# Initial weight loads moved from the Activation queue to SP, and one one-hot product of the routing step moved from VectorE to GpSimd with its own semaphore

A Trainium2 kernel in raw Bass, reviewed for correctness before it was run.

## The reference

~~~python
import numpy as np
import jax
import jax.numpy as jnp
def _softmax(x, axis=-1):
    return jax.nn.softmax(x, axis=axis)
def _gelu(x):
    return jax.nn.gelu(x, approximate=True)
def _silu(x):
    return jax.nn.silu(x)
def _sigmoid(x):
    return jax.nn.sigmoid(x)
def _layernorm(x, axis=-1, eps=1e-05):
    m = jnp.mean(x, axis=axis, keepdims=True)
    v = jnp.var(x, axis=axis, keepdims=True)
    return (x - m) / jnp.sqrt(v + eps)
def _scatter_add(tgt, idx, src, axis=0):
    return tgt.at[idx].add(src)
def _segment_sum(src, seg, n):
    return jax.ops.segment_sum(src, seg, n)
kernel_name = 'mk_seq_preln_d1_jaxref_r4_13ca23'
def setup_inputs(seed: int=0):
    np.random.seed(seed)
    _w = jnp.asarray
    def _L0_attn_setup():
        import jax, jax.numpy as jnp
        import numpy as np
        EMBED = 256
        EXPAND = 128
        B, T = (4, 512)
        PI = 3.141592653589793
        EPS = 1e-05
        def _gla_scan(q, k, v, g):
            Bq, Tq, H, Dk = q.shape
            Dv = v.shape[-1]
            scale = Dk ** (-0.5)
            def step(S, inp):
                qt, kt, vt, gt = inp
                S = S * jnp.exp(gt)[..., None] + kt[..., None] * vt[..., None, :]
                o = jnp.einsum('bhk,bhkv->bhv', qt * scale, S)
                return (S, o)
            S0 = jnp.zeros((Bq, H, Dk, Dv), q.dtype)
            seq = tuple((jnp.moveaxis(a, 1, 0) for a in (q, k, v, g)))
            _, out = jax.lax.scan(step, S0, seq)
            return jnp.moveaxis(out, 0, 1)
        key = jax.random.key(seed)
        ks = jax.random.split(key, 8)
        std = 0.02
        return {'x': jax.random.normal(ks[0], (B, T, EMBED), jnp.float32), 'wq': jax.random.normal(ks[1], (EMBED, EMBED), jnp.float32) * std, 'wk': jax.random.normal(ks[2], (EMBED, EMBED), jnp.float32) * std, 'wv': jax.random.normal(ks[3], (EMBED, EMBED), jnp.float32) * std, 'wo': jax.random.normal(ks[4], (EMBED, EMBED), jnp.float32) * std, 'wg1': jax.random.normal(ks[5], (EMBED, EXPAND), jnp.float32) * std, 'wg2': jax.random.normal(ks[6], (EXPAND, EMBED), jnp.float32) * std, 'norm_w': jnp.ones((EMBED,), jnp.float32)}
    _L0_attn_in = _L0_attn_setup()
    def _L0_ffn_setup():
        import jax, jax.numpy as jnp
        import numpy as np
        E, D, F = (8, 256, 1024)
        B, S = (4, 512)
        def _layernorm(x, g, b, eps=1e-05):
            mu = jnp.mean(x, axis=-1, keepdims=True)
            var = jnp.var(x, axis=-1, keepdims=True)
            return (x - mu) * jax.lax.rsqrt(var + eps) * g + b
        key = jax.random.key(seed)
        ks = jax.random.split(key, 5)
        return {'input_features': jax.random.normal(ks[0], (B, S, D), jnp.float32), 'centroids': jax.random.normal(ks[1], (E, D), jnp.float32) * 0.1, 'ln_g': jnp.ones((E, D), jnp.float32), 'ln_b': jnp.zeros((E, D), jnp.float32), 'w1': jax.random.normal(ks[2], (E, F, D), jnp.float32) * (1.0 / np.sqrt(D).astype(np.float32)), 'b1': jnp.zeros((E, F), jnp.float32), 'w2': jax.random.normal(ks[3], (E, D, F), jnp.float32) * (1.0 / np.sqrt(F).astype(np.float32)), 'b2': jnp.zeros((E, D), jnp.float32)}
    _L0_ffn_in = _L0_ffn_setup()
    _d = {'L0_attn_x': _L0_attn_in['x'], 'L0_attn_wq': _L0_attn_in['wq'], 'L0_attn_wk': _L0_attn_in['wk'], 'L0_attn_wv': _L0_attn_in['wv'], 'L0_attn_wo': _L0_attn_in['wo'], 'L0_attn_wg1': _L0_attn_in['wg1'], 'L0_attn_wg2': _L0_attn_in['wg2'], 'L0_attn_norm_w': _L0_attn_in['norm_w'], 'L0_ffn_centroids': _L0_ffn_in['centroids'], 'L0_ffn_ln_g': _L0_ffn_in['ln_g'], 'L0_ffn_ln_b': _L0_ffn_in['ln_b'], 'L0_ffn_w1': _L0_ffn_in['w1'], 'L0_ffn_b1': _L0_ffn_in['b1'], 'L0_ffn_w2': _L0_ffn_in['w2'], 'L0_ffn_b2': _L0_ffn_in['b2']}
    _x0 = _d['L0_attn_x']
    _d['L0_attn_x'] = jax.random.normal(jax.random.fold_in(jax.random.key(seed), 1), (8, 512, 256), dtype=_x0.dtype)
    del _x0
    return _d
def reference(L0_attn_x, L0_attn_wq, L0_attn_wk, L0_attn_wv, L0_attn_wo, L0_attn_wg1, L0_attn_wg2, L0_attn_norm_w, L0_ffn_centroids, L0_ffn_ln_g, L0_ffn_ln_b, L0_ffn_w1, L0_ffn_b1, L0_ffn_w2, L0_ffn_b2):
    def _L0_attn_ref(x, wq, wk, wv, wo, wg1, wg2, norm_w):
        import jax, jax.numpy as jnp
        import numpy as np
        EMBED = 256
        EXPAND = 128
        B, T = (4, 512)
        PI = 3.141592653589793
        EPS = 1e-05
        def _gla_scan(q, k, v, g):
            Bq, Tq, H, Dk = q.shape
            Dv = v.shape[-1]
            scale = Dk ** (-0.5)
            def step(S, inp):
                qt, kt, vt, gt = inp
                S = S * jnp.exp(gt)[..., None] + kt[..., None] * vt[..., None, :]
                o = jnp.einsum('bhk,bhkv->bhv', qt * scale, S)
                return (S, o)
            S0 = jnp.zeros((Bq, H, Dk, Dv), q.dtype)
            seq = tuple((jnp.moveaxis(a, 1, 0) for a in (q, k, v, g)))
            _, out = jax.lax.scan(step, S0, seq)
            return jnp.moveaxis(out, 0, 1)
        Bx, Tx, E = x.shape
        d = EXPAND
        H = E // d
        q = jax.nn.silu(x @ wq)
        k = jax.nn.sigmoid(x @ wk)
        v = x @ wv
        f = 1.0 - k
        log_f = jnp.log(f)
        q4 = q.reshape(Bx, Tx, H, d)
        k4 = k.reshape(Bx, Tx, H, d)
        v4 = v.reshape(Bx, Tx, H, d)
        f4 = f.reshape(Bx, Tx, H, d)
        g4 = log_f.reshape(Bx, Tx, H, d)
        sign_f = jnp.sign(f4 - 0.5)
        theta = jnp.cumsum(sign_f, axis=1) * PI
        sin, cos = (jnp.sin(theta), jnp.cos(theta))
        qr = jnp.concatenate([q4 * cos, q4 * sin], axis=-1)
        kr = jnp.concatenate([k4 * cos, k4 * sin], axis=-1)
        g = jnp.concatenate([g4, g4], axis=-1)
        out = _gla_scan(qr, kr, v4, g)
        out = out.reshape(Bx, Tx, E)
        gate = jax.nn.sigmoid(x @ wg1 @ wg2)
        out = out * gate
        mu = jnp.mean(out, axis=-1, keepdims=True)
        var = jnp.mean(jnp.square(out - mu), axis=-1, keepdims=True)
        out = (out - mu) * jax.lax.rsqrt(var + EPS) * norm_w
        return out @ wo
    def _L0_ffn_ref(input_features, centroids, ln_g, ln_b, w1, b1, w2, b2):
        import jax, jax.numpy as jnp
        import numpy as np
        E, D, F = (8, 256, 1024)
        B, S = (4, 512)
        def _layernorm(x, g, b, eps=1e-05):
            mu = jnp.mean(x, axis=-1, keepdims=True)
            var = jnp.var(x, axis=-1, keepdims=True)
            return (x - mu) * jax.lax.rsqrt(var + eps) * g + b
        Bf, Sf, Df = input_features.shape
        x = input_features.reshape(-1, Df)
        aff = x @ centroids.T
        assign = jnp.argmax(aff, axis=1)
        order = jnp.argsort(assign)
        xs = x[order]
        es = assign[order]
        alpha = jax.nn.sigmoid(jnp.take_along_axis(aff[order], es[:, None], axis=1))
        nE = centroids.shape[0]
        y = jnp.zeros_like(xs)
        for e in range(nE):
            h = _layernorm(xs, ln_g[e], ln_b[e])
            h = jax.nn.relu(h @ w1[e].T + b1[e])
            ye = xs + h @ w2[e].T + b2[e]
            y = y + jnp.where((es == e)[:, None], ye, 0.0)
        out_sorted = alpha * y + (1.0 - alpha) * xs
        inv = jnp.argsort(order)
        return out_sorted[inv].reshape(Bf, Sf, Df)
    x = L0_attn_x
    x = x + _L0_attn_ref(_layernorm(x, axis=-1), L0_attn_wq, L0_attn_wk, L0_attn_wv, L0_attn_wo, L0_attn_wg1, L0_attn_wg2, L0_attn_norm_w)
    x = x + _L0_ffn_ref(_layernorm(x, axis=-1), L0_ffn_centroids, L0_ffn_ln_g, L0_ffn_ln_b, L0_ffn_w1, L0_ffn_b1, L0_ffn_w2, L0_ffn_b2)
    return x
_drawn_inputs = setup_inputs
def setup_inputs(seed=0):
    import zlib
    import numpy as np
    out = dict(_drawn_inputs(seed))
    spreads = {'L0_attn_norm_w': (1.0, 0.2),
     'L0_ffn_ln_g': (1.0, 0.2),
     'L0_ffn_ln_b': (0.0, 0.277),
     'L0_ffn_b1': (0.0, 0.273),
     'L0_ffn_b2': (0.0, 0.1)}
    factors = {}
    for name, (base, spread) in spreads.items():
        noise = np.random.default_rng([zlib.crc32(name.encode()), seed]).standard_normal(out[name].shape)
        drawn = base * np.exp(spread * noise) if base else spread * noise
        out[name] = jnp.asarray(drawn.astype(out[name].dtype))
    for name, factor in factors.items():
        out[name] = (out[name] * factor).astype(out[name].dtype)
    return out
~~~

## The kernel before

This version passed the check below.

Parts that the change does not touch are left out, as marked.

~~~python
from contextlib import ExitStack
from collections import namedtuple
import numpy as np
import concourse.bass as bass
from concourse import mybir
ALU = mybir.AluOpType
ACT = mybir.ActivationFunctionType
F32 = mybir.dt.float32
BF16 = mybir.dt.bfloat16
F32R = mybir.dt.float32r
I32 = mybir.dt.int32
U8 = mybir.dt.uint8
AX_X = mybir.AxisListType.X
P = 128
EPS = 1e-5
Step = namedtuple("Step", "half par of")
def before(s, n):
    v = s.par - n
    return Step(s.half + v // s.of, v % s.of, s.of)
def number(s):
    return s.half * s.of + s.par
def need(eng, sem, per, s, k):
# ... lines 23 to 30 left out
def build_program(nc, x, wq, wk, wv, wo, wg1, wg2, norm_w, centroids_t, ln_g, ln_b, w1_t, b1, w2_t, b2, out):
    NSEQ, T, D = x.shape
    G1 = wg1.shape[1]
    E = b2.shape[0]
    F = w1_t.shape[1] // (E * (D // P))
    TJ = T // P
    DC = D // P
    H = D // P
    NCH = H * TJ
    FC = F // P
    N = NSEQ * T
    NT = N // P
    TILES = NT + E - 1
    TS = TILES + 1
    LEVELS = 7
    HALF = P // 2
    QSCALE = (2.0 * P) ** -0.5
    RW = 2 * D + 1
    SKIP = 2 * N
    SLOTS = 4
    PAIRS = NCH // 2
    LAST = (TILES - 1) // SLOTS
    assert D == 2 * P and T == 4 * P and G1 == P and NSEQ % 2 == 0 and E == 8
    rows = nc.dram_tensor("routed_rows", (N, RW), F32, kind="Internal").ap()
    ctx = ExitStack()
    with ctx:
        def sb(name, shape, dt):
            return ctx.enter_context(nc.sbuf_tensor(name, shape, dt))
        def sem(name):
            return ctx.enter_context(nc.semaphore(name))
        w1_sb = sb("w1_sb", [P, E * DC * F], F32)
        PHASE1_AB = 24576
        ARENA = 33808
# ... lines 64 to 101 left out
        row_sb = lay.take(TJ * RW + 4)[:, 0:TJ * RW]
        wo_sb = lay.take(DC * D)
        mask_f = xn2[:, 0:LEVELS * 2 * HALF]
        lay3 = Layout(0, PHASE1_AB)
# ... lines 106 to 113 left out
        w1_now = lay3.take(DC * F)
        lay2 = Layout(PHASE1_AB, ARENA)
        WIDE = NT * E
        aff_max = lay2.take(NT)
        is_max = lay2.take(WIDE)
        first = lay2.take(NT)
        onehot = lay2.take(WIDE)
        count_e = lay2.take(WIDE)
        cum_e = lay2.take(WIDE)
        place = is_max
        slot = lay2.take(NT)
        slot_i = lay2.take(NT).bitcast(I32)
        hi_i = lay2.take(NT).bitcast(I32)
        lo_i = lay2.take(NT).bitcast(I32)
        hi_f = lay2.take(NT)
        lo_f = lay2.take(NT)
        small = lay2.take(12 * E)
        ntile_i = lay2.take(2 * E).bitcast(I32)
        ge_f = lay2.take(TS * E)
        texp_f = lay2.take(TS)
        slot_f = lay2.take(4 * TS)
        lo_hot = lay2.take(NT * P // 2).bitcast(BF16)
        hi_hot = lay2.take(NT * 3 * TS // 2).bitcast(BF16)
        iota_r = lay2.take(P)
        k_mix = [sb(f"k_mix{i}", [P, PAIRS * P], F32)[:, :] for i in range(2)]
        b2_sb = Layout(max(lay2.at, lay3.at), ARENA).take(E * D)
        ident = sb("ident", [P, P], F32)
        ones = sb("ones", [P, P], F32)
        masks = sb("masks", [P, LEVELS * NCH * HALF], U8)
        y_out = [k_mix[i // 2][:, i % 2 * D:(i % 2 + 1) * D] for i in range(SLOTS)]
        over_masks = masks[:, :].bitcast(F32)
        xl_t = [over_masks[:, i * DC * P:(i + 1) * DC * P] for i in range(2)]
        y_sb = over_masks[:, 2 * DC * P:2 * DC * P + D]
        below = over_masks[:, 2 * DC * P + D:2 * DC * P + D + P]
        norm_col = sb("norm_col", [P, DC], F32)
        cent_sb = sb("cent_sb", [P, DC * E], F32)
        g_col = sb("g_col", [P, E * DC], F32)
        b_col = sb("b_col", [P, E * DC], F32)
        b1_col = sb("b1_col", [P, E * FC], F32)
        aff = sb("aff", [P, NT * E], F32)
        iota_e = sb("iota_e", [P, E], F32)
        iota_t = sb("iota_t", [P, TS], F32)
        iota_p = sb("iota_p", [P, 1], F32)
        minus_half = sb("minus_half", [P, TJ], F32)
        tile_expert = sb("tile_expert", [P, TS], I32)
        take_idx = sb("take_idx", [P, TS], I32)
        put_idx = sb("put_idx", [P, TS], I32)
        take_now = sb("take_now", [P, SLOTS], I32)
        put_now = sb("put_now", [P, SLOTS], I32)
# ... lines 163 to 168 left out
        bank_a = [ctx.enter_context(nc.psum_tensor(f"bank_a{i}", [P, 512], F32)) for i in range(2)]
        bank_l = [ctx.enter_context(nc.psum_tensor(f"bank_l{i}", [P, 512], F32)) for i in range(2)]
        bank_b = [ctx.enter_context(nc.psum_tensor(f"bank_b{i}", [P, 512], F32)) for i in range(2)]
        bank_c = [ctx.enter_context(nc.psum_tensor(f"bank_c{i}", [P, 512], F32)) for i in range(2)]
# ... lines 173 to 176 left out
        s_wvg = sem("wvg_loaded")
        s_wo_in = sem("wo_loaded")
        s_small = sem("small_loaded")
        s_w1 = sem("w1_loaded")
        s_w2 = sem("w2_loaded")
        s_b2 = sem("b2_loaded")
# ... lines 183 to 216 left out
        s_k7 = sem("k_transposed")
        s_kt = sem("k_tok_ready")
        s_kv = sem("kv_done")
        s_state = sem("state_ready")
        s_o = sem("o_done")
        s_og = sem("o_gated")
        s_on = sem("on_ready")
        s_ot = sem("on_transposed")
        s_ont = sem("ont_ready")
        s_y = sem("proj_done")
        s_x1 = sem("x1_ready")
        s_xn2 = sem("xn2_ready")
        s_t2 = sem("xn2_transposed")
        s_xn2t = sem("xn2t_ready")
        s_affz = sem("aff_done")
        s_best = sem("best_ready")
        s_aff = sem("aff_ready")
        s_alpha = sem("alpha_ready")
        s_base = sem("base_ready")
        s_zn = sem("zn_ready")
        s_r = sem("route_step")
        s_rank = sem("ranks_done")
        s_hot = sem("onehots_ready")
        s_inv = sem("inverse_done")
        s_idx = sem("indices_ready")
        s_take = sem("take_idx_ready")
        s_rows = [sem(f"rows_gathered{i}") for i in range(SLOTS)]
        s_zt = sem("z_transposed")
        s_xl = sem("xl_ready")
        s_h = sem("h_done")
        s_hb = sem("h_biased")
        s_now = sem("w1_now_ready")
        s_wh = sem("w2_high_ready")
        s_wl = [sem(f"w2_low{i}_ready") for i in range(2)]
        s_hl = sem("h_low_ready")
        s_hr = sem("h_high_ready")
        s_ye = sem("y_done")
        s_yb = sem("y_biased")
        s_yo = sem("y_ready")
        s_put = sem("put_idx_ready")
        s_out = [sem(f"rows_out{i}") for i in range(SLOTS)]
        s_mask = sem("mask_made")
        def tiles(buf, w=D):
            return buf.rearrange("p (j d) -> p j d", d=w)
        def tree(buf, l):
            n = H * T
            at = 0 if l == 0 else 2 * n - (2 * n >> l)
# ... lines 264 to 271 left out
        K_EVEN, Q_EVEN, Q_ODD, K_ODD = 0, P, 2 * P, 3 * P
        PAIR = 4 * P
# ... lines 274 to 281 left out
        KEY, QUERY = (K_EVEN, K_ODD), (Q_EVEN, Q_ODD)
# ... lines 283 to 322 left out
        def ones_wide():
            return ones[:, 0:1].broadcast_to([P, WIDE])
        def low_w2(eng, t, n):
            e = eng.value_load(expert_of(t), min_val=0, max_val=E - 1)
# ... lines 327 to 339 left out
            with eng.Fori(1, NSEQ // 2 - 1) as half:
                for par in range(2):
                    a = Step(half, par, 2)
                    step(a, before(a, 1), before(a, 2), before(a, -1))
            for i in range(NSEQ - 2, NSEQ + 2):
                at(i)
        def rounds(eng, turn):
            for i in range(SLOTS):
                turn(Step(0, i, SLOTS))
            with eng.Fori(1, LAST - 1) as r:
                for i in range(SLOTS):
                    turn(Step(r, i, SLOTS))
            for i in range((LAST - 1) * SLOTS, TILES):
                turn(Step(i // SLOTS, i % SLOTS, SLOTS))
        def exists(t):
            return not isinstance(t.half, int) or number(t) < TILES
        @block.sync
        def _(sp):
            sp.sem_inc(s_row_out, 16)
            sp.dma_start(tiles(x_sb[0]), x_t[0]).then_inc(s_x[0], 16)
            sp.dma_start(wk_sb.rearrange("p (c n) -> p c n", c=DC), wk.rearrange("(c p) n -> p c n", p=P)).then_inc(s_wqk, 16)
            sp.dma_start(wq_sb.rearrange("p (c n) -> p c n", c=DC), wq.rearrange("(c p) n -> p c n", p=P)).then_inc(s_wqk, 16)
            sp.dma_start(tiles(x_sb[1]), x_t[1]).then_inc(s_x[1], 16)
            def step(a, b, c, nxt):
                if nxt is not None and b is not None:
                    need_apart(sp, s_xn, TJ, b, TJ)
                    sp.dma_start(tiles(x_sb[nxt.par]), seq_rows(x_t, nxt)).then_inc(s_x[nxt.par], 16)
                if b is not None:
                    need_apart(sp, s_x1, 2, b, 0)
                    sp.dma_start(tiles(x_res), seq_rows(x_t, b)).then_inc(s_xres, 16)
                if c is not None:
                    need_apart(sp, s_zn, TJ, c, TJ)
                    need_apart(sp, s_base, 1, c, 1)
                    need_apart(sp, s_alpha, 1, c, 1)
                    sp.dma_start(seq_rows(rows_t, c), tiles(row_sb, RW)).then_inc(s_row_out, 16)
                if a is None and b is not None:
                    need(sp, s_o, 2, b, 2)
                    need(sp, s_og, 2, b, 2)
                    for e in range(E):
                        w = slice(e * FC * D, (e + 1) * FC * D)
                        sp.dma_start(w2_sb[:, w], w2_t[:, w]).then_inc(s_w2, 16)
            pipeline(sp, step)
            need(sp, s_y, 2, Step(NSEQ // 2 - 1, 1, 2), 2)
            sp.wait_ge(s_row_out, 16 * NSEQ + 16)
            sp.dma_start(b2_sb, b2.rearrange("e f -> (e f)").partition_broadcast(P)).then_inc(s_b2, 16)
        @block.gpsimd
        def _(pool):
# ... lines 387 to 398 left out
            pool.iota(iota_e[:, :], pattern=[[1, E]], base=0, channel_multiplier=0, allow_small_or_imprecise_dtypes=True)
            pool.iota(iota_t[:, :], pattern=[[1, TS]], base=0, channel_multiplier=0, allow_small_or_imprecise_dtypes=True)
            own(pool.iota(iota_p[:, :], pattern=[[0, 1]], base=0, channel_multiplier=1, allow_small_or_imprecise_dtypes=True))
            pool.sem_inc(s_const, 1)
# ... lines 403 to 423 left out
            def step(a, b, c, nxt):
# ... lines 425 to 427 left out
                if a is not None:
# ... lines 429 to 431 left out
                    for l in range(1, LEVELS + 1):
                        if l > 1:
                            need(pool, s_tree, LEVELS, a, l - 1)
                        two = tree(dec, l - 1).rearrange("p (n two) -> p n two", two=2)
                        pool.tensor_tensor(tree(dec, l), two[:, :, 0], two[:, :, 1], ALU.mult).then_inc(s_tree, 1)
                if c is not None:
                    need(pool, s_xn2, TJ, c, 0)
                    norm("u", c)
                if a is not None:
                    need(pool, s_q, H, a, H)
                    need(pool, s_k, H, a, H)
                    need(pool, s_dz, H, a, 0)
                    pool.tensor_tensor(split_chunks(qk), split_chunks(q_raw), keys(kq[a.par]), ALU.mult).then_inc(s_qk, 1)
                    need(pool, s_o, 2, before(a, 2), 2)
                    pool.tensor_tensor(queries(kq[a.par]), q_raw.rearrange("p (m s) -> p m s", s=2 * P),
                                       tree(dec, 0).rearrange("p (m s) -> p m s", s=2 * P), ALU.mult).then_inc(s_q0, 1)
                if nxt is not None:
                    need(pool, s_xn, TJ, nxt, 0)
                    norm("x", nxt)
                if c is not None:
                    need(pool, s_zn, TJ, c, 0)
                    norm("z", c)
                    need(pool, s_xn2, TJ, c, TJ)
                    pool.wait_ge(s_row_out, number(c) * 16 + 16)
                    pool.tensor_tensor(tiles(row_sb, RW)[:, :, D:2 * D], tiles(x1), tiles(xn2), ALU.add).then_inc(s_base, 1)
            norm("x", Step(0, 0, 2))
            make_masks()
            pipeline(pool, step)
            pool.wait_ge(s_aff, NSEQ + 1)
            made += 1 + 4 * LEVELS
            own(pool.iota(iota_r, pattern=[[1, P]], base=0, channel_multiplier=0, allow_small_or_imprecise_dtypes=True))
            own(pool.affine_select(out=below, in_=ones[:, :], compare_op=ALU.is_gt, fill=0.0, base=0,
                                   pattern=[[1, P]], channel_multiplier=-1))
            pool.sem_inc(s_const, 1)
            pool.wait_ge(s_row_out, 16 * NSEQ + 16)
            pool.wait_ge(s_idx, 3)
            def gather(t):
                p = t.par
                need(pool, s_yo, 1, before(t, SLOTS), 1)
                pool.tensor_copy(take_now[:, p:p + 1], column(take_idx, t)).then_inc(s_take, 1)
                need_apart(pool, s_take, 1, t, 1)
                pool.indirect_dma_start(out=gathered[p], out_offset=None, in_=rows,
                                        in_offset=bass.IndirectOffsetOnAxis(ap=take_now[:, p:p + 1], axis=0)).then_inc(s_rows[p], 16)
            def scatter(t):
                p = t.par
                if not isinstance(t.half, int) or t.half > 0:
                    pool.wait_ge(s_out[p], t.half * 16)
                pool.tensor_copy(put_now[:, p:p + 1], column(put_idx, t)).then_inc(s_put, 1)
                need_apart(pool, s_put, 1, t, 1)
                need_apart(pool, s_yo, 1, t, 1)
                pool.indirect_dma_start(out=out, out_offset=bass.IndirectOffsetOnAxis(ap=put_now[:, p:p + 1], axis=0),
                                        in_=y_out[p], in_offset=None, bounds_check=N - 1, oob_is_err=False).then_inc(s_out[p], 16)
            for p in range(SLOTS):
                gather(Step(0, p, SLOTS))
            low_w2(pool, Step(0, 0, SLOTS), 1)
            def turn(t):
                if exists(before(t, -1)):
                    low_w2(pool, before(t, -1), 1)
                if exists(before(t, -SLOTS)):
                    gather(before(t, -SLOTS))
                scatter(t)
            rounds(pool, turn)
            for p in range(SLOTS):
                pool.wait_ge(s_out[p], 16 * ((TILES - p + SLOTS - 1) // SLOTS))
        @block.scalar
        def _(act):
            start_at_one(act, [s_mix, s_xn, s_f, s_on, s_xnt, s_k, s_qs, s_g1, s_v, s_gate, s_kt, s_ont, s_xn2, s_xn2t, s_aff, s_alpha, s_zn, s_xl, s_now, s_wh, s_hr])
            act.dma_start(wg1_sb.rearrange("p (c n) -> p c n", c=DC), wg1.rearrange("(c p) n -> p c n", p=P)).then_inc(s_wvg, 16)
            act.dma_start(wv_sb.rearrange("p (c n) -> p c n", c=DC), wv.rearrange("(c p) n -> p c n", p=P)).then_inc(s_wvg, 16)
            act.dma_start(wg2_sb, wg2).then_inc(s_wvg, 16)
            act.dma_start(wo_sb.rearrange("p (c n) -> p c n", c=DC), wo.rearrange("(c p) n -> p c n", p=P)).then_inc(s_wo_in, 16)
            act.dma_start(norm_col[:, :], norm_w).then_inc(s_wo_in, 16)
            act.dma_start(cent_sb[:, :], centroids_t).then_inc(s_small, 16)
            act.dma_start(g_col[:, :], ln_g).then_inc(s_small, 16)
            act.dma_start(b_col[:, :], ln_b).then_inc(s_small, 16)
            act.dma_start(b1_col[:, :], b1).then_inc(s_small, 16)
            for e in range(E):
                act.dma_start(w1_sb[:, e * DC * F:(e + 1) * DC * F], w1_t[:, e * DC * F:(e + 1) * DC * F]).then_inc(s_w1, 16)
            def copy(dst, src):
                return act.activation(dst, src, ACT.Copy)
            def mix(b, l, h):
                need(act, s_lev, H * LEVELS, b, H * (l - 1) + h + 1 if l > 0 else 0)
                if l == 0:
                    need(act, s_k, H, b, h + 1)
                for odd in range(2):
                    if l > 0:
                        need(act, s_up, 2 * H * LEVELS, b, 2 * (H * (l - 1) + h) + odd + 1)
                    copy(mixed_to(k_mix[l % 2], h, l, odd), mixed_from(kq[b.par], h, l, odd)).then_inc(s_mix, 1)
            def normed(n, dst, src, s, j, done):
                act.activation(dst, tiles(src)[:, j], ACT.Identity, bias=shift[n][:, j:j + 1],
                               scale=rstd[n][:, j:j + 1]).then_inc(done, 1)
            def x_norm(a):
                need(act, s_shift["x"], 1, a, 1)
                need(act, s_tp, DC, a, 0)
                for j in range(TJ):
                    normed("x", tiles(xn)[:, j], x_sb[a.par], a, j, s_xn)
            def xn_copy(a, i):
                need(act, s_tp, DC, a, i + 1)
                if i == 0:
                    need(act, s_gz, 2, a, 0)
                copy(xn_t[:, i * T:(i + 1) * T], bank_a[i][:, :]).then_inc(s_xnt, 1)
# ... lines 533 to 640 left out
            pipeline(act, step)
            act.wait_ge(s_small, 64)
            act.wait_ge(s_idx, 3)
            def gains(t):
# ... lines 645 to 647 left out
                for i in range(DC):
                    act.activation(xl_t[t.par % 2][:, i * P:(i + 1) * P], bank_b[0][:, i * P:(i + 1) * P], ACT.Identity,
                                   bias=b_col[:, bass.ds(e * DC + i, 1)], scale=g_col[:, bass.ds(e * DC + i, 1)]).then_inc(s_xl, 1)
            def copy_w1(t, n):
                e = act.value_load(expert_of(t), min_val=0, max_val=E - 1)
                need(act, s_h, 2, before(t, 1), n + 1)
                w = slice(n * F // 2, (n + 1) * F // 2)
                src = w1_sb[:, bass.ds(e * (DC * F), DC * F)].rearrange("p (c f) -> p c f", c=DC)
                copy(w1_now.rearrange("p (c f) -> p c f", c=DC)[:, :, w], src[:, :, w]).then_inc(s_now, 1)
            def high_w2(t, n):
# ... lines 658 to 667 left out
            def turn(t):
# ... lines 669 to 677 left out
                if two is not None:
                    gains(two)
                    copy_w1(two, 1)
            act.wait_ge(s_w1, 16 * E)
            act.wait_ge(s_w2, 16 * E)
            act.wait_ge(s_row_out, 16 * NSEQ + 16)
# ... lines 684 to 694 left out
        def _(pe):
# ... lines 696 to 800 left out
            def out_proj(c, half, j):
                need(pe, s_ont, DC, c, DC)
                for i in range(DC):
                    t0 = i * T + (2 * half + j) * P
                    m = pe.matmul(bank_c[half][:, j * D:(j + 1) * D], o_t[:, t0:t0 + P], wo_sb[:, i * D:(i + 1) * D],
                                  start=(i == 0), stop=(i == DC - 1))
                if j == 1:
# ... lines 808 to 815 left out
            def affinity(c, n):
# ... lines 817 to 819 left out
                m = pe.matmul(bank_c[0][:, j * E:(j + 1) * E], xn2_t[:, i * T + j * P:i * T + (j + 1) * P],
                              cent_sb[:, i * E:(i + 1) * E], start=(i == 0), stop=(i == DC - 1))
                if n == DC * TJ - 1:
                    m.then_inc(s_affz, 1)
            def step(a, b, c, nxt):
# ... lines 825 to 827 left out
                if b is not None and isinstance(b.half, int) and number(b) == 0:
                    pe.wait_ge(s_wo, DC)
                    pe.wait_ge(s_small, 64)
                of(b, level, 0, 0)
                of(a, transposes, 0)
# ... lines 833 to 867 left out
                of(a, gate_proj, 0)
                if a is None:
                    of(b, outputs, 0)
                    of(b, outputs, 1)
                    of(c, xn2_transposes)
                    for n in range(DC * TJ):
                        of(c, affinity, n)
                    return
                of(c, xn2_transposes)
                of(a, gate_proj, 1)
                of(a, diagonal, 0)
                if b is not None:
                    outputs(b, 0, None if c is None else lambda n: affinity(c, n))
                of(a, diagonal, 1)
                of(b, outputs, 1)
            pe.wait_ge(s_const, 1)
            pe.wait_ge(s_wqk, 32)
            pipeline(pe, step)
            pe.wait_ge(s_r, 5)
            pe.wait_ge(s_const, 2)
            pe.matmul(bank_a[0][:, 0:WIDE], below, onehot, start=True, stop=True)
            pe.matmul(bank_a[1][:, 0:WIDE], ones[:, :], onehot, start=True, stop=True).then_inc(s_rank, 1)
            for g in range(4):
                pe.wait_ge(s_hot, g + 4)
                for t in range(g * NT // 4, (g + 1) * NT // 4):
                    m = pe.matmul(bank_b[1][:, 0:3 * TS], lo_hot[:, t * P:(t + 1) * P], hi_hot[:, t * 3 * TS:(t + 1) * 3 * TS],
                                  start=(t == 0), stop=(t == NT - 1))
            m.then_inc(s_inv, 1)
            def z_transposes(t):
                p = t.par
                pe.wait_ge(s_rows[p], t.half * 16 + 16)
                need(pe, s_xl, DC, t, 0)
                for i in range(DC):
                    m = pe.transpose(bank_b[0][:, i * P:(i + 1) * P], gathered[p][:, i * P:(i + 1) * P], ident[:, :])
                m.then_inc(s_zt, 1)
            def up(t):
                need(pe, s_xl, DC, t, DC)
                for k in range(FC):
                    if k % 4 == 0:
                        need(pe, s_hb, 2, before(t, 1), k // 4 + 1)
                        need(pe, s_now, 2, t, k // 4 + 1)
                    for i in range(DC):
                        m = pe.matmul(bank_a[k // 4][:, k % 4 * P:(k % 4 + 1) * P], w1_now[:, i * F + k * P:i * F + (k + 1) * P],
                                      xl_t[t.par % 2][:, i * P:(i + 1) * P], start=(i == 0), stop=(i == DC - 1))
                    if k % 4 == 3:
                        m.then_inc(s_h, 1)
            def down(t):
# ... lines 915 to 926 left out
            pe.wait_ge(s_idx, 3)
            pe.wait_ge(s_w1, 16 * E)
            z_transposes(Step(0, 0, SLOTS))
            z_transposes(Step(0, 1, SLOTS))
# ... lines 931 to 940 left out
        def _(dve):
# ... lines 942 to 953 left out
            def shifts(n, s):
                need(dve, s_rstd[n], 1, s, 1)
                dve.scalar_tensor_tensor(out=shift[n][:, :], in0=mom[n][:, :, 0], scalar=-1.0, in1=rstd[n][:, :],
                                         op0=ALU.mult, op1=ALU.mult).then_inc(s_shift[n], 1)
            def x_stats(a):
                dve.wait_ge(s_x[a.par], a.half * 16 + 16)
                stats("x", x_sb[a.par], a)
            def update(b, l, h):
# ... lines 962 to 965 left out
                for second in range(2):
                    half = updated(kq[b.par], h, l, second)
                    dve.tensor_tensor(half, half, factor(decay[b.par], h, l, second), ALU.mult).then_inc(s_up, 1)
            def pick(b, l):
                if l == 0:
# ... lines 971 to 978 left out
            def attn_diagonal(a, h):
                need(dve, s_o, 2, before(a, 2), 2)
                need(dve, s_dz, H, a, h + 1)
                dve.tensor_tensor(attn_t[a.par][:, h * T:(h + 1) * T].rearrange("p (n t) -> p n t", t=P),
                                  bank_a[1 - h][:, :].rearrange("p (n t) -> p n t", t=P),
                                  ident[:, :].unsqueeze(1).broadcast_to([P, TJ, P]), ALU.mult).then_inc(s_at0, 1)
            def largest(c):
                need(dve, s_affz, 1, c, 1)
# ... lines 987 to 994 left out
            def q_mult(a, h):
                need(dve, s_qs, H, a, h + 1)
                dve.tensor_tensor(q_raw[:, h * T:(h + 1) * T], bank_a[h][:, :], q_raw[:, h * T:(h + 1) * T],
                                  ALU.mult).then_inc(s_q, 1)
            def residual(c, half):
                need(dve, s_y, 2, c, half + 1)
# ... lines 1001 to 1005 left out
            def states(b):
# ... lines 1007 to 1009 left out
                for c in range(1, TJ - 1):
                    for h in range(H):
# ... lines 1012 to 1016 left out
                        dve.scalar_tensor_tensor(out=state[:, n * P:(n + 1) * P], in0=state[:, (n - H) * P:(n - H + 1) * P],
                                                 scalar=f7[:, h * TJ + c:h * TJ + c + 1],
                                                 in1=bank_b[n // 4][:, n % 4 * P:(n % 4 + 1) * P],
                                                 op0=ALU.mult, op1=ALU.add).then_inc(s_state, 1)
            def gating(b, i):
                if i == 0:
# ... lines 1023 to 1026 left out
                dve.scalar_tensor_tensor(out=o_sb[:, w], in0=bank_b[i][:, :], scalar=QSCALE, in1=gate[b.par][:, w],
                                         op0=ALU.mult, op1=ALU.mult).then_inc(s_og, 1)
            def step(a, b, c, nxt):
                def of(s, f, *args):
# ... lines 1031 to 1099 left out
                if b is None:
                    dve.wait_ge(s_mask, 1)
                    dve.tensor_copy(masks[:, :].rearrange("p (l m s) -> p l m s", m=PAIRS, s=HALF),
                                    mask_f.rearrange("p (l s) -> p l s", s=HALF).unsqueeze(2).broadcast_to([P, 2 * LEVELS, PAIRS, HALF])).then_inc(s_mask, 1)
                    dve.wait_ge(s_mask, 2)
            x_stats(Step(0, 0, 2))
            shifts("x", Step(0, 0, 2))
            dve.wait_ge(s_wo_in, 32)
            for i in range(DC):
                dve.tensor_scalar(wo_sb[:, i * D:(i + 1) * D], wo_sb[:, i * D:(i + 1) * D], norm_col[:, i:i + 1], None,
                                  ALU.mult).then_inc(s_wo, 1)
            pipeline(dve, step)
            done = 0
# ... lines 1113 to 1119 left out
            def over_t(ap):
                return ap.unsqueeze(1).broadcast_to([P, NT, E])
            def over_e(ap):
                return ap.unsqueeze(2).broadcast_to([P, NT, E])
            dve.wait_ge(s_aff, NSEQ + 1)
            dve.wait_ge(s_zn, TJ * NSEQ + 1)
# ... lines 1126 to 1128 left out
            own(dve.scalar_tensor_tensor(out=te(is_max), in0=te(is_max), scalar=-float(E), in1=over_t(iota_e[:, :]),
                                         op0=ALU.mult, op1=ALU.add))
            own(dve.tensor_reduce(first, te(is_max), AX_X, ALU.min))
            own(dve.scalar_tensor_tensor(out=te(onehot), in0=over_t(iota_e[:, :]), scalar=-float(E), in1=over_e(first),
                                         op0=ALU.add, op1=ALU.is_equal))
            dve.wait_ge(s_rank, 1)
            own(dve.tensor_copy(count_e.rearrange("p (e t) -> p t e", e=E), te(bank_a[1][:, 0:WIDE])))
            own(dve.tensor_tensor_scan(out=cum_e, data0=ones_wide(), data1=count_e, initial=0.0, op0=ALU.mult, op1=ALU.add))
            upto = small[:, 0:E]
            n_e = small[:, E:2 * E]
            prior = small[:, 2 * E:3 * E]
            n_up = small[:, 3 * E:4 * E]
            nt_e = small[:, 4 * E:5 * E]
            t_upto = small[:, 5 * E:6 * E]
            off = small[:, 6 * E:7 * E]
            own(dve.tensor_copy(upto, cum_e.rearrange("p (e t) -> p e t", e=E)[:, :, NT - 1]))
            own(dve.tensor_reduce(n_e, count_e.rearrange("p (e t) -> p e t", e=E), AX_X, ALU.add))
            own(dve.tensor_tensor(prior, upto, n_e, ALU.subtract))
            own(dve.tensor_scalar(n_up, n_e, float(P - 1), None, ALU.add))
            own(dve.tensor_copy(ntile_i[:, 0:E], n_up))
            own(dve.tensor_scalar(ntile_i[:, E:2 * E], ntile_i[:, 0:E], 7, None, ALU.arith_shift_right))
            own(dve.tensor_copy(nt_e, ntile_i[:, E:2 * E]))
            own(dve.tensor_tensor_scan(out=t_upto, data0=ones[:, 0:E], data1=nt_e, initial=0.0, op0=ALU.mult, op1=ALU.add))
            own(dve.tensor_tensor(off, t_upto, nt_e, ALU.subtract))
            own(dve.scalar_tensor_tensor(out=off, in0=off, scalar=float(P), in1=prior, op0=ALU.mult, op1=ALU.subtract))
            own(dve.tensor_tensor(cum_e, cum_e, count_e, ALU.subtract))
            own(dve.tensor_tensor(te(place), te(bank_a[0][:, 0:WIDE]), cum_e.rearrange("p (e t) -> p t e", e=E), ALU.add))
            own(dve.tensor_tensor(te(place), te(place), over_t(off), ALU.add))
            own(dve.tensor_tensor(place, place, onehot, ALU.mult))
            own(dve.tensor_reduce(slot, te(place), AX_X, ALU.add))
            own(dve.tensor_copy(slot_i, slot))
            own(dve.tensor_scalar(hi_i, slot_i, 7, None, ALU.arith_shift_right))
            own(dve.tensor_scalar(lo_i, slot_i, P - 1, None, ALU.bitwise_and))
            own(dve.tensor_copy(hi_f, hi_i))
            own(dve.tensor_copy(lo_f, lo_i))
            hot = hi_hot.rearrange("p (t k s) -> p t k s", k=3, s=TS)
            wide = [P, NT, TS]
            dve.tensor_tensor(hot[:, :, 0, :], iota_t[:, :].unsqueeze(1).broadcast_to(wide), hi_f.unsqueeze(2).broadcast_to(wide),
                              ALU.is_equal).then_inc(s_hot, 1)
            dve.wait_ge(s_hot, 1)
            dve.tensor_scalar(hot[:, :, 1, :], hot[:, :, 0, :], iota_p[:, 0:1], None, ALU.mult).then_inc(s_hot, 1)
            dve.tensor_tensor(hot[:, :, 2, :], hot[:, :, 0, :], iota_t[:, 0:NT].unsqueeze(2).broadcast_to(wide),
                              ALU.mult).then_inc(s_hot, 1)
            dve.wait_ge(s_const, 2)
            lo3 = lo_hot.rearrange("p (t r) -> p t r", r=P)
            for g in range(4):
                n = NT // 4
                dve.tensor_tensor(lo3[:, g * n:(g + 1) * n], iota_r.unsqueeze(1).broadcast_to([P, n, P]),
                                  lo_f[:, g * n:(g + 1) * n].unsqueeze(2).broadcast_to([P, n, P]), ALU.is_equal).then_inc(s_hot, 1)
            own(dve.tensor_tensor(ge_f[:, 0:TS * (E - 1)].rearrange("p (s e) -> p s e", e=E - 1),
                                  iota_t[:, :].unsqueeze(2).broadcast_to([P, TS, E - 1]),
                                  t_upto[:, 0:E - 1].unsqueeze(1).broadcast_to([P, TS, E - 1]), ALU.is_ge))
            own(dve.tensor_reduce(texp_f, ge_f[:, 0:TS * (E - 1)].rearrange("p (s e) -> p s e", e=E - 1), AX_X, ALU.add))
            dve.tensor_copy(tile_expert[:, :], texp_f).then_inc(s_idx, 1)
            dve.wait_ge(s_inv, 1)
            own(dve.tensor_copy(slot_f[:, 0:3 * TS], bank_b[1][:, 0:3 * TS]))
            own(dve.scalar_tensor_tensor(out=slot_f[:, 3 * TS:4 * TS], in0=slot_f[:, 2 * TS:3 * TS], scalar=float(P),
                                         in1=slot_f[:, TS:2 * TS], op0=ALU.mult, op1=ALU.add))
            own(dve.tensor_scalar(slot_f[:, 0:TS], slot_f[:, 0:TS], -float(SKIP), float(SKIP), ALU.mult, ALU.add))
            dve.tensor_copy(take_idx[:, :], slot_f[:, 3 * TS:4 * TS]).then_inc(s_idx, 1)
            dve.tensor_tensor(put_idx[:, :], slot_f[:, 0:TS], slot_f[:, 3 * TS:4 * TS], ALU.add).then_inc(s_idx, 1)
            dve.wait_ge(s_idx, 3)
            dve.wait_ge(s_b2, 16)
            def bias_h(t, n):
                e = dve.value_load(expert_of(t), min_val=0, max_val=E - 1)
                need(dve, s_hl, 2, t, 0)
                need(dve, s_h, 2, t, n + 1)
                b = b1_col[:, bass.ds(e * FC + n * FC // 2, FC // 2)]
                dve.tensor_tensor(h_sb[:, n * 512:(n + 1) * 512].rearrange("p (k t) -> p k t", t=P),
                                  bank_a[n][:, :].rearrange("p (k t) -> p k t", t=P),
                                  b.unsqueeze(2).broadcast_to([P, FC // 2, P]), ALU.add).then_inc(s_hb, 1)
            def low_h(t):
                for n in range(2):
# ... lines 1202 to 1205 left out
            def finish(t):
# ... lines 1207 to 1214 left out
                dve.scalar_tensor_tensor(out=y_out[p], in0=y_sb, scalar=gathered[p][:, 2 * D:2 * D + 1],
                                         in1=gathered[p][:, D:2 * D], op0=ALU.mult, op1=ALU.add).then_inc(s_yo, 1)
            def turn(t):
                one = before(t, -1) if exists(before(t, -1)) else None
# ... lines 1219 to 1231 left out
def kernel(**inputs):
# ... lines 1233 to 1241 left out
    E, F, D = g["ffn_w1"].shape
    arrays = {
        "x": odd_reversed(g["attn_x"]).reshape(g["attn_x"].shape), "wq": g["attn_wq"], "wk": g["attn_wk"], "wv": g["attn_wv"], "wo": g["attn_wo"],
        "wg1": g["attn_wg1"], "wg2": g["attn_wg2"], "norm_w": columns(g["attn_norm_w"][None]),
        "centroids": g["ffn_centroids"].reshape(E, D // P, P).transpose(2, 1, 0).reshape(P, -1),
        "ln_g": columns(g["ffn_ln_g"]), "ln_b": columns(g["ffn_ln_b"]),
        "w1": g["ffn_w1"].reshape(E, F, D // P, P).transpose(3, 0, 2, 1).reshape(P, -1),
        "b1": columns(g["ffn_b1"]),
        "w2": g["ffn_w2"].reshape(E, D, F // P, P).transpose(3, 0, 2, 1).reshape(P, -1),
        "b2": g["ffn_b2"],
# ... lines 1252 to 1254 left out
    args = [nc.dram_tensor(k, v.shape, mybir.dt.from_np(v.dtype), kind="ExternalInput").ap() for k, v in arrays.items()]
    shape = g["attn_x"].shape
    out = nc.dram_tensor("out", (shape[0] * shape[1], shape[2]), F32, kind="ExternalOutput").ap()
# ... lines 1258 to 1261 left out
~~~

## The change

The change takes work off two busy engines. The loads of `wo`, `norm_w`, the centroids, the layer-norm columns, `b1` and all of `w1` are issued from SP instead of ScalarE, so that ScalarE starts computing earlier. In the routing step, the product of the high one-hot with the tile number is computed by GpSimd while VectorE goes on with the other products and the low one-hots. TensorE waits for it through the new semaphore `s_hot_t`.

~~~diff
--- before.py
+++ after.py
@@ -133,8 +133,10 @@
         texp_f = lay2.take(TS)
         slot_f = lay2.take(4 * TS)
         lo_hot = lay2.take(NT * P // 2).bitcast(BF16)
         hi_hot = lay2.take(NT * 3 * TS // 2).bitcast(BF16)
+        hot = hi_hot.rearrange("p (t k s) -> p t k s", k=3, s=TS)
+        wide = [P, NT, TS]
         iota_r = lay2.take(P)
         k_mix = [sb(f"k_mix{i}", [P, PAIRS * P], F32)[:, :] for i in range(2)]
         b2_sb = Layout(max(lay2.at, lay3.at), ARENA).take(E * D)
         ident = sb("ident", [P, P], F32)
@@ -236,8 +238,9 @@
         s_zn = sem("zn_ready")
         s_r = sem("route_step")
         s_rank = sem("ranks_done")
         s_hot = sem("onehots_ready")
+        s_hot_t = sem("onehots_times_tile_ready")
         s_inv = sem("inverse_done")
         s_idx = sem("indices_ready")
         s_take = sem("take_idx_ready")
         s_rows = [sem(f"rows_gathered{i}") for i in range(SLOTS)]
@@ -359,8 +362,16 @@
             sp.dma_start(tiles(x_sb[0]), x_t[0]).then_inc(s_x[0], 16)
             sp.dma_start(wk_sb.rearrange("p (c n) -> p c n", c=DC), wk.rearrange("(c p) n -> p c n", p=P)).then_inc(s_wqk, 16)
             sp.dma_start(wq_sb.rearrange("p (c n) -> p c n", c=DC), wq.rearrange("(c p) n -> p c n", p=P)).then_inc(s_wqk, 16)
             sp.dma_start(tiles(x_sb[1]), x_t[1]).then_inc(s_x[1], 16)
+            sp.dma_start(wo_sb.rearrange("p (c n) -> p c n", c=DC), wo.rearrange("(c p) n -> p c n", p=P)).then_inc(s_wo_in, 16)
+            sp.dma_start(norm_col[:, :], norm_w).then_inc(s_wo_in, 16)
+            sp.dma_start(cent_sb[:, :], centroids_t).then_inc(s_small, 16)
+            sp.dma_start(g_col[:, :], ln_g).then_inc(s_small, 16)
+            sp.dma_start(b_col[:, :], ln_b).then_inc(s_small, 16)
+            sp.dma_start(b1_col[:, :], b1).then_inc(s_small, 16)
+            for e in range(E):
+                sp.dma_start(w1_sb[:, e * DC * F:(e + 1) * DC * F], w1_t[:, e * DC * F:(e + 1) * DC * F]).then_inc(s_w1, 16)
             def step(a, b, c, nxt):
                 if nxt is not None and b is not None:
                     need_apart(sp, s_xn, TJ, b, TJ)
                     sp.dma_start(tiles(x_sb[nxt.par]), seq_rows(x_t, nxt)).then_inc(s_x[nxt.par], 16)
@@ -462,8 +473,11 @@
             own(pool.iota(iota_r, pattern=[[1, P]], base=0, channel_multiplier=0, allow_small_or_imprecise_dtypes=True))
             own(pool.affine_select(out=below, in_=ones[:, :], compare_op=ALU.is_gt, fill=0.0, base=0,
                                    pattern=[[1, P]], channel_multiplier=-1))
             pool.sem_inc(s_const, 1)
+            pool.wait_ge(s_hot, 1)
+            pool.tensor_tensor(hot[:, :, 2, :], hot[:, :, 0, :], iota_t[:, 0:NT].unsqueeze(2).broadcast_to(wide),
+                               ALU.mult).then_inc(s_hot_t, 1)
             pool.wait_ge(s_row_out, 16 * NSEQ + 16)
             pool.wait_ge(s_idx, 3)
             def gather(t):
                 p = t.par
@@ -498,16 +512,8 @@
             start_at_one(act, [s_mix, s_xn, s_f, s_on, s_xnt, s_k, s_qs, s_g1, s_v, s_gate, s_kt, s_ont, s_xn2, s_xn2t, s_aff, s_alpha, s_zn, s_xl, s_now, s_wh, s_hr])
             act.dma_start(wg1_sb.rearrange("p (c n) -> p c n", c=DC), wg1.rearrange("(c p) n -> p c n", p=P)).then_inc(s_wvg, 16)
             act.dma_start(wv_sb.rearrange("p (c n) -> p c n", c=DC), wv.rearrange("(c p) n -> p c n", p=P)).then_inc(s_wvg, 16)
             act.dma_start(wg2_sb, wg2).then_inc(s_wvg, 16)
-            act.dma_start(wo_sb.rearrange("p (c n) -> p c n", c=DC), wo.rearrange("(c p) n -> p c n", p=P)).then_inc(s_wo_in, 16)
-            act.dma_start(norm_col[:, :], norm_w).then_inc(s_wo_in, 16)
-            act.dma_start(cent_sb[:, :], centroids_t).then_inc(s_small, 16)
-            act.dma_start(g_col[:, :], ln_g).then_inc(s_small, 16)
-            act.dma_start(b_col[:, :], ln_b).then_inc(s_small, 16)
-            act.dma_start(b1_col[:, :], b1).then_inc(s_small, 16)
-            for e in range(E):
-                act.dma_start(w1_sb[:, e * DC * F:(e + 1) * DC * F], w1_t[:, e * DC * F:(e + 1) * DC * F]).then_inc(s_w1, 16)
             def copy(dst, src):
                 return act.activation(dst, src, ACT.Copy)
             def mix(b, l, h):
                 need(act, s_lev, H * LEVELS, b, H * (l - 1) + h + 1 if l > 0 else 0)
@@ -887,9 +893,10 @@
             pe.wait_ge(s_const, 2)
             pe.matmul(bank_a[0][:, 0:WIDE], below, onehot, start=True, stop=True)
             pe.matmul(bank_a[1][:, 0:WIDE], ones[:, :], onehot, start=True, stop=True).then_inc(s_rank, 1)
             for g in range(4):
-                pe.wait_ge(s_hot, g + 4)
+                pe.wait_ge(s_hot, g + 3)
+                pe.wait_ge(s_hot_t, 1)
                 for t in range(g * NT // 4, (g + 1) * NT // 4):
                     m = pe.matmul(bank_b[1][:, 0:3 * TS], lo_hot[:, t * P:(t + 1) * P], hi_hot[:, t * 3 * TS:(t + 1) * 3 * TS],
                                   start=(t == 0), stop=(t == NT - 1))
             m.then_inc(s_inv, 1)
@@ -1160,16 +1167,12 @@
             own(dve.tensor_scalar(hi_i, slot_i, 7, None, ALU.arith_shift_right))
             own(dve.tensor_scalar(lo_i, slot_i, P - 1, None, ALU.bitwise_and))
             own(dve.tensor_copy(hi_f, hi_i))
             own(dve.tensor_copy(lo_f, lo_i))
-            hot = hi_hot.rearrange("p (t k s) -> p t k s", k=3, s=TS)
-            wide = [P, NT, TS]
             dve.tensor_tensor(hot[:, :, 0, :], iota_t[:, :].unsqueeze(1).broadcast_to(wide), hi_f.unsqueeze(2).broadcast_to(wide),
                               ALU.is_equal).then_inc(s_hot, 1)
             dve.wait_ge(s_hot, 1)
             dve.tensor_scalar(hot[:, :, 1, :], hot[:, :, 0, :], iota_p[:, 0:1], None, ALU.mult).then_inc(s_hot, 1)
-            dve.tensor_tensor(hot[:, :, 2, :], hot[:, :, 0, :], iota_t[:, 0:NT].unsqueeze(2).broadcast_to(wide),
-                              ALU.mult).then_inc(s_hot, 1)
             dve.wait_ge(s_const, 2)
             lo3 = lo_hot.rearrange("p (t r) -> p t r", r=P)
             for g in range(4):
                 n = NT // 4
~~~

## The check

The check is the build for the chip, then a run in the instruction-level simulator with its race detector on. The run must end, and the outputs must be finite and agree with the reference within bounds. The ways it can end:

A. it passes
B. a data race: two accesses to the same memory (SBUF, PSUM or DRAM) that nothing orders, a PSUM bank conflict among them
C. a semaphore race: a wait that different increments can meet, or an increment or clear that is not ordered with a wait and can change what the wait sees
D. deadlock or hang: instructions wait on each other for ever, whether the build finds the cycle, the simulator stops, or the run times out
E. NaN or inf turns up in an output or on the way
F. wrong values: finite, but they differ from the reference by more than the check allows
G. a read of memory that was never written or still holds another tile's data, or an access out of bounds
H. the build refuses the kernel: no space, an operand or instruction that the hardware rules do not allow, or a check of the builder such as low-precision accumulation
I. the chip stops the program with an error

## The review, before the run

Sizes: N = 4096, NT = 32, TILES = 39, TS = 40, NCH = 8.

**`s_hot` counts.** VectorE used to make seven increments: three products, then four low groups. It now makes six. `hot[:, :, 0, :]` gives 1, `hot[:, :, 1, :]` gives 2, and the low groups give 3 to 6. TensorE waits for `g + 3`, so group g waits for exactly its own low one-hots and everything VectorE issued before them. Only VectorE increments `s_hot`.

**`s_hot_t`.** There is one GpSimd increment and TensorE waits for 1 before the first matmul. It is absent from the `start_at_one` list shown, so nothing seen there meets the wait early.

**Read after write on `hot[:, :, 0, :]`.** GpSimd has `pool.wait_ge(s_hot, 1)`, which VectorE's compare increments on completion. In the routing step VectorE only reads that slice afterwards. Safe.

**Concurrent writes.** VectorE writes slice 1 while GpSimd writes slice 2. They interleave in runs of 40 bf16, or 80 bytes, and share no byte. A detector that compared whole spans would complain. However, `row_sb` already has GpSimd filling columns D to 2D while other columns of each row are filled under separate semaphores. That pattern passed, so byte-accurate tracking is likely. This place deserves the least trust.

**Arena reuse.** `hi_hot` lies over phase-one buffers. By the takes, it covers about 28536 to 30456 of the arena. VectorE already wrote slice 0 across this range behind `s_aff` and `s_zn`. GpSimd's write follows that write through `s_hot`, so it inherits the same ordering. No added VectorE wait on another engine stood between the old slice 2 write and `s_hot` 1.

The new op runs before `pool.wait_ge(s_row_out, ...)`. That matters only if `hi_hot` overlaps `row_sb`. lay2 ends near 30584. If `lay` ends at 33808, with `row_sb` and `wo_sb` its last takes, `row_sb` starts near 31240. There is then no overlap, and the old VectorE write had no such explicit wait either.

**`iota_t` on GpSimd.** It is written before `own(pool.iota(iota_p...))`, whose completion is awaited. VectorE already relied on that same chain through `s_const`. Safe.

**Deadlock.** GpSimd raises `s_const` to 2 before it waits for `s_hot`. TensorE needs `s_const` 2 for the rank matmuls, and VectorE needs `s_rank` before `s_hot` 1. GpSimd's product then releases TensorE, `s_inv` releases VectorE, and GpSimd waits for `s_idx` 3 only afterwards. There is no cycle.

**Moved DMAs.** Totals are unchanged: `s_wo_in` 2 × 16 = 32, `s_small` 4 × 16 = 64, `s_w1` 8 × 16 = 128. Every consumer waits for the full total, so increments arriving in any order cannot mislead one. All are issued before SP's first pipeline wait, so VectorE's early `dve.wait_ge(s_wo_in, 32)` can be met. Destinations are fresh at that point. VectorE's use of `b1_col` is ordered through TensorE's `s_small` wait and `s_h`. Queueing later `x` loads behind 8 MiB of `w1` costs time only. The Trainium skill's DMA page says issuing engines share the same 16 DMA engines and that completion semaphores are what give order. The code relies on exactly those.

**Operands and scope.** The GpSimd product has no PSUM operand, all start at partition 0, and free dims are [32, 40] with a zero-step broadcast. `iota_t[:, 0:NT]` is within 40 columns. `hot` and `wide` are now defined in the enclosing function, after `hi_hot`, and are visible to both engine bodies. A mixed bf16 × fp32 product on GpSimd is a small build risk.

**Numerics.** The values are integers from 0 to 31 times 0 or 1, exact in bf16. Slice 2 keeps its meaning.

**Semaphore supply.** One more is needed, and the visible list stays below the 256 on the core, of which some are reserved.

Chances: A 0.91, B 0.03, C 0.01, D 0.01, E 0.005, F 0.01, G 0.005, H 0.015, I 0.005.

Forecast: A

## The result

The version passed the check.

## Which parts matter

Each of these was run through the same check:

- the change without its part at lines 363 to 466 (from `def step(a, b, c, nxt):`) of the kernel before: deadlocked ("DeadlockException: Deadlock detected! / simulate(): machine quiescent with 62 timeline(s) still parked — deadlock: /   core 0 I-1344: parked on SemWait { wait: SyncWait { sync_type: semaphore, id: 145, ant_name: Some("g1z_done"), wait_mode: sem_ge_imm, wait_value: Some(2), wait_reg: None }, receive_overhead_ns: 8 }")
- the change without its part at lines 502 to 509 (from `act.dma_start(wo_sb.rearrange("p (c n) -> p c n", c=DC), wo.rearrange(`) of the kernel before: failed with a data race ("RaceCondition: Single-core race (core 0) / WRITE(arena) without proper synchronization with prior op WRITE(arena) that updates wo_loaded to 16, but this WRITE only waited on wo_loaded >= 0. Both are SDMA packets (numbered per (queue, engine) ring, over the whole run, in the order their producers registered them): prior is packets on HWDGE queue of SP (qSPDynamicHW) engines 0,1,2,3,4,5,6,7,8,9,10,11,12,13,14,15 (#4 on engine 0); current is packets on HWDGE queue of Activation (qActDynamicHW) engines 0,1,2,3,4,5,6,7,8,9,10,11,12,13,14,15 (#3 on engine 0): ")
- the change without its part at lines 891 to 891 (from `pe.wait_ge(s_hot, g + 4)`) of the kernel before: failed with a data race ("RaceCondition: Single-core race (core 0) / READ(arena) without proper synchronization with prior op WRITE(arena) which is Pool instruction #188, but this READ is only synchronized with Pool instructions through #187. / Prior Instruction I-682 :  PL TensorTensor wait:S[onehots_ready]>=1 out=[dt.bfloat16@arena_set+57152:[[67616, 128], [120, 32], [1, 40]]] in=[dt.bfloat16@arena_set+57072:[[67616, 128], [120, 32], [1, 40]], dt.float32@iota_t_set:[[40, 128], [1, 32], [0, 40]]] op=AluOpType.mult  update:S[onehots_times_tile_ready]++1")

## Why

**The slice handed from VectorE to GpSimd.** GpSimd now reads `hot[:, :, 0, :]` and writes `hot[:, :, 2, :]`. VectorE's compare ends in `.then_inc(s_hot, 1)` and GpSimd starts with `pool.wait_ge(s_hot, 1)`. VectorE does not write slice 0 again in the code shown.

**The slice handed from GpSimd to TensorE.** The old single count on `s_hot` covered slice 2 because VectorE wrote it. Now a different engine writes it, so TensorE needs the extra `pe.wait_ge(s_hot_t, 1)`. The run that kept the old `pe.wait_ge(s_hot, g + 4)` decides this. The tool reported a read of the arena unordered against "PL TensorTensor", writing at bf16 offset 57152; the printed part does not name the reader, and in the code shown TensorE's matmuls are what reads slice 2. The takes put `hi_hot` at word 28536, which is 57072 in bf16; adding 2 × 40 gives 57152, the start of slice 2.

**The count on `s_hot`.** VectorE now makes six increments: the compare and one product, then four low groups. `g + 3` asks for 3 to 6. In the run with the old line, the last group would ask for 7, which six increments cannot reach. The race was reported first, so that hang was not run by itself. The opposite slip, `g + 2`, would let a group start before its own low one-hots were counted (not run).

**Writes side by side.** After `s_hot` reaches 1, VectorE writes slice 1 while GpSimd writes slice 2. Nothing orders the two, and nothing needs to: per tile they are separate runs of 40 bf16. The pass shows that the check accepts this interleaving.

**The moved loads.** Totals stay 32, 64 and 128, and the waits shown ask for the full total, for example `dve.wait_ge(s_wo_in, 32)`. Each load must be issued exactly once. With the Activation copies left in place, two queues wrote the same arena bytes. The report names SP packets #4 and Activation packets #3. Counted from zero, these are the `wo_sb` load behind four SP loads and behind three Activation loads.

**Lines 363 to 466.** This range spans two insertions, the SP loads and the GpSimd product, and the run left the part out as one. In VectorE's code order, `dve.wait_ge(s_wo_in, 32)` stands before `pipeline(dve, step)`. With the loads on neither queue, nothing increments `s_wo_in`, so VectorE would stop there and the pipelines would starve. The product's absence would strand TensorE at `s_hot_t`, much later. The printed waiter is on "g1z_done", one of 62 parked; the line that declares it is left out. An early stop fits the loads but is not proven by that line alone.

**No cycle.** GpSimd raises `s_const` to 2 before it waits for `s_hot`. TensorE needs that for the rank matmuls, whose `s_rank` VectorE awaits before its compare. GpSimd's `pool.wait_ge(s_idx, 3)` comes after its product.

**Numerics.** Slice 2 holds 0 or a tile number up to 31, which bf16 holds exactly.

**Not settled.** No timing is shown, so any gain is open. No run separates the two insertions of the first part, and none tests the low wait or `s_hot_t` with the right `s_hot` count.

## On a chip

The pass does not show speed: the Trainium skill's page "SBUF — State Buffer" says a VectorE instruction with two SBUF inputs contends with a GpSimd instruction that reads SBUF, and the one that issues second blocks. The low one-hot compares are such instructions, so the GpSimd product may not overlap with them on a chip. Nothing shown measures this.

## The review in hindsight

The forecast was right. What decided it was recounting `s_hot` after one of VectorE's increments had gone ("TensorE waits for `g + 3`, so group g waits for exactly its own low one-hots") and pairing that with the separate wait on `s_hot_t`. The run that kept the old line, and so lacked the wait on `s_hot_t`, failed on a read unordered with the moved write.

The count of load totals was also sound; the run with both sets of loads shows, for the `wo` load, that it must be issued once. The place given least trust, the interleaved slices, proved clean, and the review's reasoning from disjoint 80-byte runs was the right one.

One weak step: "Destinations are fresh at that point" was stated without a line. `w1_sb` is its own tensor, but `wo_sb` lies in the shared arena, whose layout is partly left out. The pass bears the statement out.

## What to carry to other kernels

When one of several writes to a buffer moves to another engine, give the reader a wait on the new writer's completion and recount every later wait on the old semaphore. Here, keeping the old wait without the new one left a read unordered with the moved write. When a load moves to another queue, issue it there and remove it from the old one: leaving both in place was a write-write race on the same bytes.
